# A change to a kernel

A Trainium2 kernel in raw Bass. Each change is traced through the code before it is run; then its result is given, and at the end why.

## The inputs

From the reference program:

~~~python
kernel_name = 'mk_decoder_preln_d1_seqx_r4_d495e4'
~~~

The reference program's inputs, by name, type and shape:

~~~text
x: float32 [2, 1024, 256]
ctx_1024: float32 [2, 154, 256]
fside_Bx16xSxS2_0: float32 [2, 16, 1024, 154]
mask_Bx16xSxS2_bk1: bool [2, 16, 1024, 154]
L0_attn_w_qkv: float32 [256, 768]
L0_attn_w_out: float32 [512, 256]
L0_attn_alpha: float32 [16]
L0_attn_beta: float32 [16]
L0_xattn_Wq: float32 [256, 1024]
L0_xattn_bq: float32 [1024]
L0_xattn_Wk: float32 [256, 1024]
L0_xattn_bk: float32 [1024]
L0_xattn_Wv: float32 [256, 1024]
L0_xattn_bv: float32 [1024]
L0_xattn_Wo: float32 [1024, 256]
L0_xattn_bo: float32 [256]
L0_ffn_gate_w: float32 [8, 256]
L0_ffn_gate_b: float32 [8]
L0_ffn_w1: float32 [8, 256, 352]
L0_ffn_b1: float32 [8, 352]
L0_ffn_w3: float32 [8, 256, 352]
L0_ffn_b3: float32 [8, 352]
L0_ffn_w2: float32 [8, 352, 256]
L0_ffn_b2: float32 [8, 256]
L0_ffn_sw1: float32 [256, 352]
L0_ffn_sb1: float32 [352]
L0_ffn_sw3: float32 [256, 352]
L0_ffn_sb3: float32 [352]
L0_ffn_sw2: float32 [352, 256]
L0_ffn_sb2: float32 [256]
~~~

## The kernel

This version passes the check below.

~~~python
from contextlib import ExitStack
import numpy as np
import concourse.bass as bass
from concourse import mybir
ALU = mybir.AluOpType
ACT = mybir.ActivationFunctionType
AX = mybir.AxisListType
F32 = mybir.dt.float32
U8 = mybir.dt.uint8
I32 = mybir.dt.int32
U32 = mybir.dt.uint32
P = 128
B = 2
S = 1024
D = 256
N = B * S
NT = N // P
NCH = 4
CT = 512
H = 16
SK = 154
HK = 160
PW = 2 * SK
NE = 8
F = 352
MT = [(0, 128), (128, 128), (256, 96)]
BIG = 3.0e38
RG = 17 * P
NS = (2 * N + NE * (P - 1)) // P
XW = D + 1
XROWS = NE * RG + 7 * P
ZROWS = 2 * N + NE * P + 7 * P
class Engine:
    def __init__(self, sem):
        self.sem, self.count, self.items = sem, 0, []
    def do(self, fn, *waits, sig=True):
        self.items.append((waits, fn, sig))
        self.count += sig
        return (self.sem, self.count)
    def dma(self, sem, total, out, in_, *waits):
        self.items.append((waits, lambda e: e.dma_start(out, in_).then_inc(sem, 16), False))
        return (sem, total)
    def wait(self, *waits):
        self.items.append((waits, None, False))
    def play(self, eng):
        seen = {}
        for waits, fn, sig in self.items:
            for sem, value in waits:
                if seen.get(id(sem), 0) < value:
                    eng.wait_ge(sem, value)
                    seen[id(sem)] = value
            if fn is not None:
                ins = fn(eng)
                if sig:
                    ins.then_inc(self.sem, 1)
def decoder(nc, A, xs, zs, out):
    with ExitStack() as ctx:
        def sb(name, shape, dt=F32):
            return ctx.enter_context(nc.sbuf_tensor(name, shape, dt))
        sems = [0]
        def sem():
            sems[0] += 1
            return ctx.enter_context(nc.semaphore(f"s{sems[0]}"))
        pe, dve, act, pool, sp = (Engine(sem()) for _ in range(5))
        banks = [ctx.enter_context(nc.psum_tensor(f"bank{i}", [P, 512], F32)) for i in range(8)]
        freed = [()] * 8
        turn = [0]
        def bank():
            i = turn[0] % 8
            turn[0] += 1
            return i, banks[i], freed[i]
        x = sb("x", [P, NT, D])
        ident = sb("ident", [P, P])
        ones = sb("ones", [P, P])
        cst = sb("cst", [P, 2])
        xn = sb("xn", [P, 4, XW])
        xnT = sb("xnT", [P, 3, 2, CT])
        st = sb("st", [P, 4, 6])
        mv = sb("mv", [P, 4, 2])
        sd = sb("sd", [P, 4])
        rs = sb("rs", [P, 4])
        dec = sb("dec", [P, 2, 2])
        dec2 = sb("dec2", [P, 2, 2])
        carry = sb("carry", [P, 2, 8])
        wq = sb("wq", [P, 2, 1024])
        wo = sb("wo", [P, 8, D])
        bqk = sb("bqk", [P, 2, 8])
        bq8 = sb("bq8", [P, 8])
        boB = sb("boB", [P, D])
        mx = sb("mx", [P, 4, 4, H])
        gw = sb("gw", [P, 2, NE])
        gbB = sb("gbB", [P, NE])
        iot = sb("iot", [P, NE])
        eoff = sb("eoff", [P, NE])
        slot = sb("slot", [P, NS])
        tokid = sb("tokid", [P, NT, 2], I32)
        b13 = sb("b13", [P, 2, 3])
        sw1 = sb("sw1", [P, 2, F])
        sw3 = sb("sw3", [P, 2, F])
        sw2 = sb("sw2", [P, 3, D])
        hA = sb("hA", [P, 256])
        hZ = sb("hZ", [P, 3, 256])
        lg = sb("lg", [P, 4, NE])
        ga = sb("ga", [P, 4, NE])
        gm = sb("gm", [P, 4])
        o1 = sb("o1", [P, NT, NE])
        o2 = sb("o2", [P, NT, NE])
        gt = sb("gt", [P, 4, NE])
        cnt = sb("cnt", [P, 5, NE])
        posf = sb("posf", [P, 2, 4])
        pos = sb("pos", [P, NCH, 2, 4], I32)
        wsel = sb("wsel", [P, 2, NT])
        nti = sb("nti", [P, NE], I32)
        ntf = sb("ntf", [P, NE])
        end = sb("end", [P, NE])
        sei = sb("sei", [P, 2, NS], I32)
        prow = sb("prow", [P, NE], I32)
        KV = sb("KV", [P, 2 * 8 * PW + 2 * 3 * 8 * P])
        kbd = KV[:, 0:4928].rearrange("p (b j n) -> p b j n", b=B, j=8)
        vbd = KV[:, 4928:11072].rearrange("p (b t j n) -> p b t j n", b=B, t=3, j=8)
        eb = KV[:, 0:NE * 960]
        R3 = sb("R3", [P, 6544])
        wqkv = R3[:, 0:1536].rearrange("p (k n) -> p k n", k=2)
        wk = R3[:, 1536:3584].rearrange("p (k n) -> p k n", k=2)
        wv = R3[:, 3584:5632].rearrange("p (k n) -> p k n", k=2)
        fs = R3[:, 0:2 * 2464].rearrange("p (s h k) -> p s h k", s=2, h=H)
        mk = R3[:, 4928:4928 + 2 * 616].bitcast(U8).rearrange("p (s h k) -> p s h k", s=2, h=H)
        sb2B = R3[:, 6160:6416]
        tri = R3[:, 6416:6544]
        ew2 = R3[:, 0:NE * 768]
        wout = sb("wout", [P, 4, D])
        R2 = sb("R2", [P, 5120])
        ctxT = R2[:, 0:616].rearrange("p (k n) -> p k n", k=2)
        ctxV = R2[:, 616:2152].rearrange("p (k b t n) -> p k b t n", k=2, b=B, t=3)
        bvB = R2[:, 2152:3176]
        sel = R2[:, 3176:3688].rearrange("p (j n) -> p j n", j=4)
        selT = R2[:, 3688:4200].rearrange("p (j n) -> p j n", j=4)
        pT = R2[:, 0:3072].rearrange("p (s j t q) -> p s j t q", s=2, j=2, t=3)
        oT = R2[:, 3072:5120].rearrange("p (j q) -> p j q", j=8)
        xsl = R2[:, 0:6 * XW].rearrange("p (s n) -> p s n", s=6)
        xsT = R2[:, 1542:2054].rearrange("p (s k q) -> p s k q", s=2, k=2)
        sA = R2[:, 2054:2758].rearrange("p (s n) -> p s n", s=2)
        sZ = R2[:, 2758:3462].rearrange("p (s n) -> p s n", s=2)
        sT = R2[:, 3462:4230].rearrange("p (s m q) -> p s m q", s=2, m=3)
        cmp_ = R2[:, 4230:4230 + NS * NE].rearrange("p (s n) -> p s n", s=NS)
        se = R2[:, 4542:4542 + 2 * NS].rearrange("p (i s) -> p i s", i=2)
        R1 = sb("R1", [P, 12288])
        qb = R1[:, 0:1024].rearrange("p (k n) -> p k n", k=2)
        kb = R1[:, 1024:2048].rearrange("p (k n) -> p k n", k=2)
        kvb = R1[:, 2048:3072].rearrange("p (k n) -> p k n", k=2)
        runs = [R1[:, a:a + 4096].rearrange("p (w j n) -> p w j n", w=2, j=4) for a in (3072, 8192)]
        tmp = R1[:, 7168:8192]
        den = R2[:, 4200:4712]
        qT = R1[:, 0:2048].rearrange("p (j n) -> p j n", j=8)
        att = R1[:, 2048:12288].rearrange("p (s h k) -> p s h k", s=4, h=H)
        ew13 = R1[:, 0:NE * 1408]
        sY = R1[:, 11264:12288].rearrange("p (s n) -> p s n", s=4)
        zb = R1[:, 0:8192].rearrange("p (c w t n) -> p c w t n", c=NCH, w=2, t=4)
        def load(q, parts, *waits):
            s = sem()
            total = 16 * len(parts)
            for o, i in parts:
                q.dma(s, total, o, i, *waits)
            return (s, total)
        def rows(v, n):
            return v.rearrange("(a n) -> a n", a=1).broadcast_to([P, n])
        xv = A["x"].rearrange("b (t p) d -> p (b t) d", p=P)
        outv = out.rearrange("b (t p) d -> p (b t) d", p=P)
        t_id = load(act, [(ident[:, :], A["ident"]), (cst[:, :], A["cst"])])
        t_ctx = load(act, [(ctxT, A["ctxT"].rearrange("(k p) n -> p k n", p=P)),
                           (bqk[:, :, :], A["bqk"])])
        t_x = [load(sp, [(x[:, i:i + 2, :], xv[:, i:i + 2, :]) for i in (0, 2)])]
        t_wk = load(sp, [(wk, A["L0_xattn_Wk"].rearrange("(k p) n -> p k n", p=P))])
        t_wqkv = load(sp, [(wqkv, A["L0_attn_w_qkv"].rearrange("(k p) n -> p k n", p=P))])
        t_cst = load(act, [(dec[:, :, :], A["decay"]), (sel, A["sel"]), (selT, A["selT"])])
        for c in range(1, NCH):
            t_x.append(load(sp, [(x[:, 4 * c:4 * c + 4, :], xv[:, 4 * c:4 * c + 4, :])]))
        t_ctxV = load(act, [(R2[:, 616:2152].rearrange("p (k n) -> p k n", k=2),
                             A["ctxV"].rearrange("(k p) n -> p k n", p=P)),
                            (bvB, rows(A["L0_xattn_bv"], 1024))])
        t_wv = load(sp, [(wv, A["L0_xattn_Wv"].rearrange("(k p) n -> p k n", p=P))])
        t_wout = load(sp, [(wout[:, :, :], A["L0_attn_w_out"].rearrange("(k p) n -> p k n", p=P))])
        t_wq = load(sp, [(wq[:, :, :], A["L0_xattn_Wq"].rearrange("(k p) n -> p k n", p=P))])
        t_wo = load(sp, [(wo[:, :, :], A["L0_xattn_Wo"].rearrange("(k p) n -> p k n", p=P)),
                         (boB[:, :], rows(A["L0_xattn_bo"], D))])
        t_sm = load(sp, [(gw[:, :, :], A["gateT"]), (gbB[:, :], rows(A["L0_ffn_gate_b"], NE)),
                         (b13[:, :, :], A["b13"]),
                         (iot[:, :], A["iota"]), (eoff[:, :], A["eoff"]),
                         (slot[:, :], A["slot"]), (tokid[:, :, :], A["tokid"]),
                         (sw1[:, :, :], A["L0_ffn_sw1"].rearrange("(k p) n -> p k n", p=P)),
                         (sw3[:, :, :], A["L0_ffn_sw3"].rearrange("(k p) n -> p k n", p=P)),
                         (sw2[:, 0:2, :], A["L0_ffn_sw2"][0:256].rearrange("(k p) n -> p k n", p=P)),
                         (sw2[0:96, 2, :], A["L0_ffn_sw2"][256:352])])
        xs_sem = sem()
        xs_total = [0]
        xp_sem = sem()
        sp.dma(xp_sem, 16, xs[NE * RG:XROWS, :], A["pad"][NE * P:15 * P, :])
        t_kz = pool.do(lambda e: e.memset(kbd, 0.0))
        t_vz = pool.do(lambda e: e.memset(vbd, 0.0))
        t_on = pool.do(lambda e: e.memset(ones[:, :], 1.0))
        t_c0 = pool.do(lambda e: e.memset(cnt[:, 4, :], 0.0))
        xn_free = [()]
        ring = [0]
        xnT_free = [(), (), ()]
        def norm(c, ready):
            for i in range(4):
                t = 4 * c + i
                a = dve.do(lambda e, t=t, i=i: e.bn_stats(st[:, i, :], x[:, t, :]), *ready)
                a = dve.do(lambda e, i=i: e.bn_aggr(mv[:, i, :], st[:, i, :]), a)
            s = act.do(lambda e: e.activation(sd[:, :], mv[:, :, 1], ACT.Sqrt, bias=cst[:, 0:1]), a, t_id)
            r = dve.do(lambda e: e.reciprocal(rs[:, :], sd[:, :]), s)
            for i in range(4):
                t = 4 * c + i
                a = dve.do(lambda e, t=t, i=i: e.tensor_scalar(xn[:, i, 0:D], x[:, t, :], mv[:, i, 0:1],
                                                                rs[:, i:i + 1], ALU.subtract, ALU.mult),
                           r, *xn_free[0])
            xn_free[0] = ()
            return a
        def turned(a):
            r = ring[0] % 3
            ring[0] += 1
            done = []
            for k in range(2):
                n, ps, fr = bank()
                for i in range(4):
                    w = pe.do(lambda e, ps=ps, i=i, k=k: e.transpose(
                        ps[:, i * P:(i + 1) * P], xn[:, i, k * P:(k + 1) * P], ident[:, :]),
                        a, t_id, *fr, sig=(i == 3))
                g = act.do(lambda e, ps=ps, k=k, r=r: e.copy(xnT[:, r, k, :], ps[:, :]), w, *xnT_free[r])
                freed[n] = (g,)
                done.append(g)
            xn_free[0] += (w,)
            return r, tuple(done)
        decayed = []
        def decays():
            t_d = act.do(lambda e: e.activation(dec2[:, :, :], dec[:, :, :], ACT.Exp, scale=-1.0), t_cst)
            t_d = dve.do(lambda e: e.tensor_scalar(dec2[:, :, :], dec2[:, :, :], 1.0, None, ALU.add), t_d)
            t_d = dve.do(lambda e: e.reciprocal(dec2[:, :, :], dec2[:, :, :]), t_d)
            decayed.append(dve.do(lambda e: e.tensor_scalar(dec2[:, :, :], dec2[:, :, :], 1e-8, None, ALU.max), t_d))
        tmp_free = [()]
        den_free = [()]
        run_free = [(), ()]
        chunk_free = [()]
        carried = [None]
        lin = {}
        def scan(c, rT):
            r, xT = rT
            run = runs[c % 2]
            def project(blk):
                n, ps, fr = bank()
                for k in range(2):
                    w = pe.do(lambda e, ps=ps, k=k, blk=blk: e.matmul(
                        ps[:, :], wqkv[:, k, blk * P:(blk + 1) * P], xnT[:, r, k, :],
                        start=(k == 0), stop=(k == 1)), *xT, t_wqkv, *fr, sig=(k == 1))
                return n, ps, w
            tk = {}
            for name, first, buf in (("k", 2, kb), ("q", 0, qb)):
                for blk in range(2):
                    n, ps, w = project(first + blk)
                    act.do(lambda e, ps=ps: e.activation(tmp[:, 0:512], ps[:, :], ACT.Exp), w, *tmp_free[0])
                    e2 = act.do(lambda e, ps=ps: e.activation(tmp[:, 512:1024], ps[:, :], ACT.Relu))
                    freed[n] = (e2,)
                    g = dve.do(lambda e, buf=buf, blk=blk: e.scalar_tensor_tensor(
                        out=buf[:, blk, :], in0=tmp[:, 0:512], scalar=1.0, in1=tmp[:, 512:1024],
                        op0=ALU.min, op1=ALU.add), e2, *chunk_free[0])
                    tmp_free[0] = (g,)
                    tk[name, blk] = g
                    if name == "k":
                        n, ps, w = project(4 + blk)
                        g = dve.do(lambda e, ps=ps, blk=blk: e.tensor_tensor(
                            kvb[:, blk, :], ps[:, :], kb[:, blk, :], ALU.mult), w, g, *chunk_free[0])
                        freed[n] = (g,)
                        tk["kv", blk] = g
            xnT_free[r] = (w,)
            rt = {}
            for blk in range(2):
                for f in range(2):
                    j = 2 * f + blk
                    for w, src in ((0, kb), (1, kvb)):
                        init = 0.0 if c % 2 == 0 else carry[:, w, j:j + 1]
                        more = () if c % 2 == 0 else (carried[0],)
                        rt[w, j] = dve.do(lambda e, w=w, j=j, f=f, blk=blk, src=src, init=init: e.tensor_tensor_scan(
                            run[:, w, j, :], dec2[:, f, blk:blk + 1].broadcast_to([P, CT]), src[:, blk, :], init,
                            ALU.mult, ALU.add), decayed[0], tk["k", blk], tk["kv", blk], *run_free[c % 2], *more)
            more = ()
            if c % 2 == 0:
                carried[0] = dve.do(lambda e: e.tensor_copy(carry[:, :, 0:4], run[:, :, :, CT - 1]), rt[1, 3])
                more = (carried[0],)
            qk = {}
            for w in range(2):
                for j in range(4):
                    eng = pool if w == 1 else dve
                    qk[w, j] = eng.do(lambda e, w=w, j=j: e.tensor_tensor(
                        run[:, w, j, :], run[:, w, j, :], qb[:, j % 2, :], ALU.mult),
                        rt[w, j], tk["q", j % 2], *more)
            chunk_free[0] = (qk[1, 2], qk[1, 3])
            lin[c] = qk
        dens = {}
        shared = {}
        def summed(c):
            run = runs[c % 2]
            qk = lin[c]
            n, ps, fr = bank()
            for j in range(4):
                w = pe.do(lambda e, ps=ps, j=j: e.matmul(ps[:, :], sel[:, j, :], run[:, 0, j, :],
                                                         start=(j == 0), stop=(j == 3)),
                          qk[0, j], t_cst, *fr, sig=(j == 3))
            d = dve.do(lambda e, ps=ps: e.tensor_scalar(den, ps[:, :], 1e-6, None, ALU.max), w, *den_free[0])
            freed[n] = (d,)
            dens[c] = dve.do(lambda e: e.reciprocal(den, den), d)
        def divided(c):
            run = runs[c % 2]
            qk, d = lin[c], dens[c]
            on = shared[c] = []
            for j in range(4):
                n, ps, fr = bank()
                w = pe.do(lambda e, ps=ps, j=j: e.matmul(ps[:, :], selT[:, j, :], den, start=True, stop=True),
                          d, t_cst, *fr)
                g = dve.do(lambda e, ps=ps, j=j: e.tensor_tensor(
                    run[:, 1, j, :], ps[:, :], run[:, 1, j, :], ALU.mult), w, qk[1, j])
                freed[n] = (g,)
                on.append(g)
            den_free[0] = (w,)
        def mixed(c):
            run = runs[c % 2]
            on = shared[c]
            for t in range(4):
                n, ps, fr = bank()
                for j in range(4):
                    w = pe.do(lambda e, ps=ps, j=j, t=t: e.matmul(
                        ps[:, 0:D], run[:, 1, j, t * P:(t + 1) * P], wout[:, j, :],
                        start=(j == 0), stop=(j == 3)), on[j], t_wout, *fr, sig=(j == 3))
                g = dve.do(lambda e, ps=ps, c=c, t=t: e.tensor_tensor(
                    x[:, 4 * c + t, :], ps[:, 0:D], x[:, 4 * c + t, :], ALU.add), w)
                freed[n] = (g,)
            t_x[c] = g
            run_free[c % 2] = (w,)
        kv_done = []
        def keys():
            t_b = dve.do(lambda e: e.tensor_scalar(bq8[:, :], bqk[:, 0, :], 0.125, None, ALU.mult), t_ctx)
            for j in range(8):
                n, ps, fr = bank()
                for k in range(2):
                    w = pe.do(lambda e, ps=ps, k=k, j=j: e.matmul(
                        ps[:, 0:2 * SK], wk[:, k, j * P:(j + 1) * P], ctxT[:, k, :], start=(k == 0), stop=(k == 1)),
                        t_ctx, t_wk, *fr, sig=(k == 1))
                for b in range(B):
                    for r in range(2):
                        half = slice(64 * r, 64 * r + 64)
                        to = kbd[half, b, j, r * SK:(r + 1) * SK]
                        fro = ps[half, b * SK:(b + 1) * SK]
                        by = bqk[half, 1, j:j + 1]
                        if r:
                            t_k2 = dve.do(lambda e, to=to, fro=fro, by=by: e.tensor_scalar(
                                to, fro, by, None, ALU.add), w, t_kz)
                        else:
                            t_k = act.do(lambda e, to=to, fro=fro, by=by: e.activation(
                                to, fro, ACT.Identity, bias=by), w, t_kz)
                freed[n] = (t_k, t_k2)
            kv_done.extend([t_b, t_k, t_k2])
        groups = [(b, *g) for b in range(B) for g in ((0, 0, ((0, 128),)), (1, 0, ((0, 32),)),
                                                      (1, 1, ((32, 64), (64, 128))), (2, 1, ((0, 58),)))]
        def contents(count):
            for b, t, r, spans in [groups.pop(0) for _ in range(count)]:
                n, ps, fr = bank()
                for k in range(2):
                    w = pe.do(lambda e, ps=ps, k=k, b=b, t=t, r=r: e.matmul(
                        ps[:, :], ctxV[:, k, b, t, :],
                        wv[:, k, :].rearrange("p (j r d) -> p j r d", j=8, r=2)[:, :, r, :],
                        start=(k == 0), stop=(k == 1)), t_ctxV, t_wv, *fr, sig=(k == 1))
                for lo, hi in spans:
                    t_v = dve.do(lambda e, ps=ps, b=b, t=t, lo=lo, hi=hi, r=r: e.tensor_tensor(
                        vbd[lo:hi, b, t, :, 64 * r:64 * r + 64],
                        ps[lo:hi, :].rearrange("p (j d) -> p j d", j=8),
                        bvB[lo:hi, :].rearrange("p (j r d) -> p j r d", j=8, r=2)[:, :, r, :], ALU.add), w, t_vz)
                freed[n] = (t_v,)
            kv_done[3:] = [t_v, w]
        fs_sem = [sem() for _ in range(2)]
        mk_sem = [sem() for _ in range(2)]
        mk_free = [(), ()]
        fs_free = [(), ()]
        att_free = [()] * 4
        q_free = [()]
        normed = {}
        probs = {}
        sided = {}
        over = {}
        top = {}
        def queries(u, rT):
            r, xT = rT
            c, cols = u // 2, slice(u % 2 * 256, u % 2 * 256 + 256)
            for t in (2 * u, 2 * u + 1):
                a = pool.do(lambda e, t=t: e.tensor_tensor(x[:, t, :], x[:, t, :], boB[:, :], ALU.add), *xT, t_wo)
            normed[u] = (a,)
            for j in range(8):
                n, ps, fr = bank()
                for k in range(2):
                    w = pe.do(lambda e, ps=ps, k=k, j=j: e.matmul(
                        ps[:, 0:256], wq[:, k, j * P:(j + 1) * P], xnT[:, r, k, cols], start=(k == 0), stop=(k == 1)),
                        *xT, t_wq, *fr, sig=(k == 1))
                g = act.do(lambda e, ps=ps, j=j: e.activation(qT[:, j, :], ps[:, 0:256], ACT.Identity,
                                                              bias=bq8[:, j:j + 1], scale=0.125),
                           w, kv_done[0], *q_free[0])
                freed[n] = (g,)
            xnT_free[r] = (w,)
            return (g,)
        def fetch(t):
            s = t % 2
            sp.dma(fs_sem[s], 0, fs[:, s, :, :], A["fside"][t], *fs_free[s])
        def fetch_mask(t):
            s = t % 2
            sp.dma(mk_sem[s], 0, mk[:, s, :, :], A["mask"][t], *mk_free[s])
        def scores(u, tq):
            for t in (2 * u, 2 * u + 1):
                b, s, a4 = t // 8, t % 2, t % 4
                tf = (fs_sem[s], 16 * (t // 2 + 1))
                for j in range(8):
                    n, ps, fr = bank()
                    w = pe.do(lambda e, ps=ps, j=j, b=b, t=t: e.matmul(
                        ps[:, 0:PW], qT[:, j, (t % 2) * P:(t % 2 + 1) * P], kbd[:, b, j, :], start=True, stop=True),
                        *tq, kv_done[1], kv_done[2], *fr)
                    g = dve.do(lambda e, ps=ps, j=j, s=s, a4=a4: e.tensor_tensor(
                        att[:, a4, 2 * j:2 * j + 2, 0:SK],
                        ps[:, 0:PW].rearrange("p (r k) -> p r k", r=2),
                        fs[:, s, 2 * j:2 * j + 2, :], ALU.mult), w, tf, *att_free[a4])
                    freed[n] = (g,)
                q_free[0] = (w,)
                sided[t] = g
        def masked(t):
            s, a4 = t % 2, t % 4
            over[t] = dve.do(lambda e: e.scalar_tensor_tensor(
                out=att[:, a4, :, 0:SK], in0=mk[:, s, :, :], scalar=-BIG, in1=att[:, a4, :, 0:SK],
                op0=ALU.mult, op1=ALU.add), sided[t], (mk_sem[s], 16 * (t // 2 + 1)))
            fs_free[s] = (sided[t],)
            mk_free[s] = (over[t],)
            if t + 2 < NT:
                fetch(t + 2)
                fetch_mask(t + 2)
        def topped(t):
            a4 = t % 4
            g = dve.do(lambda e: e.tensor_reduce(mx[:, a4, 0, :], att[:, a4, :, 0:SK], AX.X, ALU.max), over[t])
            g = dve.do(lambda e: e.tensor_scalar(mx[:, a4, 1, :], mx[:, a4, 0, :], -1.0e38, -BIG,
                                                 ALU.is_le, ALU.mult), g)
            top[t] = dve.do(lambda e: e.scalar_tensor_tensor(
                out=mx[:, a4, 1, :], in0=mx[:, a4, 1, :], scalar=BIG, in1=mx[:, a4, 0, :],
                op0=ALU.mult, op1=ALU.subtract), g)
        def raised(t, heads):
            a4 = t % 4
            for h in heads:
                probs[t] = act.do(lambda e, h=h: e.activation(
                    att[:, a4, h, 0:SK], att[:, a4, h, 0:SK], ACT.Exp,
                    bias=mx[:, a4, 1, h:h + 1], accum_out=mx[:, a4, 2, h:h + 1]), top[t])
        def scaled(t):
            a4 = t % 4
            e1 = probs[t]
            g = dve.do(lambda e: e.reciprocal(mx[:, a4, 3, :], mx[:, a4, 2, :]), e1)
            probs[t] = pool.do(lambda e: e.tensor_tensor(
                att[:, a4, :, 0:SK], att[:, a4, :, 0:SK],
                mx[:, a4, 3, :].rearrange("p (h a) -> p h a", a=1).broadcast_to([P, H, SK]), ALU.mult), g, e1)
        def softmax(u, more):
            t0, t1 = 2 * u, 2 * u + 1
            masked(t0)
            topped(t0)
            return [lambda: None,
                    lambda: (masked(t1), topped(t1), raised(t0, range(0, 5))),
                    lambda: raised(t0, range(5, 11)),
                    lambda: raised(t0, range(11, 16)),
                    lambda: (more(), scaled(t0), raised(t1, range(0, 8))),
                    lambda: (raised(t1, range(8, 16)), scaled(t1))]
        pT_free = [(), ()]
        oT_free = [()]
        def values(u, between):
            b = u // 4
            oc = []
            pend = None
            def product(jj, s, ev):
                n, ps, fr = bank()
                for i in range(2):
                    for tt, m in enumerate([128, 128, 58]):
                        w2 = pe.do(lambda e, ps=ps, i=i, tt=tt, m=m, jj=jj, s=s: e.matmul(
                            ps[:, i * 256:(i + 1) * 256], vbd[0:m, b, tt, 2 * jj + i, :], pT[0:m, s, i, tt, :],
                            start=(tt == 0), stop=(tt == 2)), *ev, kv_done[3], *fr, sig=(tt == 2))
                pT_free[s] = (w2,)
                g = dve.do(lambda e, ps=ps, jj=jj: e.tensor_copy(
                    oT[:, 2 * jj:2 * jj + 2, :], ps[:, :].rearrange("p (i q) -> p i q", i=2)), w2, *oT_free[0])
                freed[n] = (g,)
                oc.append(g)
            for jj in range(4):
                s = jj % 2
                ev = []
                n2, ps2, fr2 = bank()
                for i in range(2):
                    j = 2 * jj + i
                    n, ps, fr = bank()
                    for tt, (lo, m) in enumerate([(0, 128), (128, 128), (256, 58)]):
                        for q in range(2):
                            a4 = (2 * u + q) % 4
                            o = ps[0:m, (2 * tt + q) * P:(2 * tt + q + 1) * P] if tt < 2 else \
                                ps2[0:m, (2 * i + q) * P:(2 * i + q + 1) * P]
                            w = pe.do(lambda e, o=o, a4=a4, j=j, lo=lo, m=m: e.transpose(
                                o, att[:, a4, 2 * j:2 * j + 2, :].rearrange("p r k -> p (r k)")[:, lo:lo + m],
                                ident[:, :]), probs[2 * u + q], *fr, *fr2, sig=(q == 1))
                        if tt == 1:
                            g = act.do(lambda e, ps=ps, s=s, i=i: e.copy(
                                pT[:, s, i, 0:2, :], ps[:, :].rearrange("p (t q) -> p t q", t=2)), w, *pT_free[s])
                            freed[n] = (g,)
                            ev.append(g)
                g = act.do(lambda e, ps2=ps2, s=s: e.copy(
                    pT[0:58, s, :, 2, :], ps2[0:58, :].rearrange("p (i q) -> p i q", i=2)), w, *pT_free[s])
                freed[n2] = (g,)
                ev.append(g)
                if pend:
                    product(*pend)
                pend = (jj, s, ev)
                if between:
                    between.pop(0)()
            for q in range(2):
                att_free[(2 * u + q) % 4] = (w,)
            product(*pend)
            if between:
                between.pop(0)()
            for q in range(2):
                t = 2 * u + q
                n, ps, fr = bank()
                for j in range(8):
                    w = pe.do(lambda e, ps=ps, j=j, q=q: e.matmul(
                        ps[:, 0:D], oT[:, j, q * P:(q + 1) * P], wo[:, j, :], start=(j == 0), stop=(j == 7)),
                        oc[j // 2], t_wo, *fr, sig=(j == 7))
                g = dve.do(lambda e, ps=ps, t=t: e.tensor_tensor(x[:, t, :], ps[:, 0:D], x[:, t, :], ALU.add),
                           w, *normed[u])
                freed[n] = (g,)
            oT_free[0] = (w,)
            t_x[u // 2] = g
            for part in between:
                part()
        def per_token(v):
            return v.rearrange("p (t a) -> p t a", a=1).broadcast_to([P, 4, NE])
        def per_expert(v):
            return v.rearrange("p (a n) -> p a n", a=1).broadcast_to([P, 4, NE])
        def dstep(fn, *waits):
            return dve.do(fn, (dve.sem, dve.count), *waits)
        x3 = {}
        n3 = {}
        added = {}
        gate_done = {}
        def third(c):
            a = n3[c]
            x3[c] = turned(a)
            for t in range(4 * c, 4 * c + 4):
                a2 = pool.do(lambda e, t=t: e.tensor_tensor(x[:, t, :], x[:, t, :], sb2B, ALU.add), a, t_s2)
            added[c] = (a2,)
        def gate(c):
            r, xT = x3[c]
            n, ps, fr = bank()
            for i in range(4):
                for k in range(2):
                    w = pe.do(lambda e, ps=ps, k=k, i=i: e.matmul(
                        ps[:, NE * i:NE * i + NE], xnT[:, r, k, i * P:(i + 1) * P], gw[:, k, :],
                        start=(k == 0), stop=(k == 1)), *xT, t_sm, *fr, sig=(k == 1))
            p1, p2 = o1[:, 4 * c:4 * c + 4, :], o2[:, 4 * c:4 * c + 4, :]
            lg4 = ps[:, 0:4 * NE].rearrange("p (t n) -> p t n", t=4)
            ids = dve.do(lambda e: e.tensor_copy(xn[:, :, D].bitcast(I32), tokid[:, 4 * c:4 * c + 4, 0]),
                         t_sm, *xn_scattered[0])
            dstep(lambda e: e.tensor_reduce(gm[:, :], lg4, AX.X, ALU.max), w)
            g = dstep(lambda e: e.tensor_tensor(lg[:, :, :], lg4, per_token(gm[:, :]), ALU.subtract))
            freed[n] = (g,)
            w = act.do(lambda e: e.activation(lg[:, :, :], lg[:, :, :], ACT.Exp), g)
            dstep(lambda e: e.tensor_reduce(gm[:, :], lg[:, :, :], AX.X, ALU.add), w)
            dstep(lambda e: e.reciprocal(gm[:, :], gm[:, :]))
            dstep(lambda e: e.tensor_tensor(lg[:, :, :], lg[:, :, :], per_token(gm[:, :]), ALU.mult))
            dstep(lambda e: e.tensor_tensor(ga[:, :, :], lg[:, :, :], per_expert(gbB[:, :]), ALU.add))
            for i, o in enumerate((p1, p2)):
                dstep(lambda e: e.tensor_reduce(gm[:, :], ga[:, :, :], AX.X, ALU.max))
                dstep(lambda e: e.tensor_tensor(gt[:, :, :], ga[:, :, :], per_token(gm[:, :]), ALU.is_ge))
                dstep(lambda e: e.tensor_tensor(gt[:, :, :], gt[:, :, :], per_expert(iot[:, :]), ALU.mult))
                dstep(lambda e: e.tensor_reduce(gm[:, :], gt[:, :, :], AX.X, ALU.max))
                dstep(lambda e, o=o: e.tensor_tensor(o, per_expert(iot[:, :]), per_token(gm[:, :]), ALU.is_equal))
                dstep(lambda e, o=o: e.tensor_tensor(gt[:, :, :], o, lg[:, :, :], ALU.mult))
                dstep(lambda e, i=i: e.tensor_reduce(wsel[:, i, 4 * c:4 * c + 4], gt[:, :, :], AX.X, ALU.add))
                if i == 0:
                    dstep(lambda e, o=o: e.scalar_tensor_tensor(
                        out=ga[:, :, :], in0=o, scalar=-BIG, in1=ga[:, :, :], op0=ALU.mult, op1=ALU.add))
            g = dstep(lambda e: e.tensor_tensor(gt[:, :, :], p1, p2, ALU.add))
            gate_done[c] = (g, ids)
        xn_scattered = [()]
        def placed(c):
            g, ids = gate_done[c]
            n, ps, fr = bank()
            gt2 = gt[:, :, :].rearrange("p t n -> p (t n)")
            pe.do(lambda e, ps=ps: e.matmul(ps[:, 0:32], tri, gt2, start=True, stop=True),
                  g, t_s2, *fr, sig=False)
            w = pe.do(lambda e, ps=ps: e.matmul(ps[:, 32:64], ones[:, :], gt2, start=True, stop=True), t_on)
            dstep(lambda e: e.tensor_copy(cnt[:, 0, :], cnt[:, 4, :]), t_c0)
            for i in range(4):
                dstep(lambda e, i=i, ps=ps: e.tensor_tensor(
                    cnt[:, i + 1, :], ps[:, 32 + NE * i:32 + NE * i + NE], cnt[:, i, :], ALU.add), w)
            p4 = ps[:, 0:32].rearrange("p (t n) -> p t n", t=4)
            g = dstep(lambda e, p4=p4: e.tensor_tensor(ga[:, :, :], p4, cnt[:, 0:4, :], ALU.add))
            freed[n] = (g,)
            dstep(lambda e: e.tensor_tensor(ga[:, :, :], ga[:, :, :], per_expert(eoff[:, :]), ALU.add))
            for i, o in enumerate((o1, o2)):
                dstep(lambda e, o=o: e.tensor_tensor(gt[:, :, :], ga[:, :, :], o[:, 4 * c:4 * c + 4, :], ALU.mult))
                dstep(lambda e, i=i: e.tensor_reduce(posf[:, i, :], gt[:, :, :], AX.X, ALU.add))
            g = dstep(lambda e: e.tensor_copy(pos[:, c, :, :], posf[:, :, :]))
            for k in range(2):
                if k == 1:
                    ids = pool.do(lambda e: e.tensor_copy(xn[:, :, D].bitcast(I32), tokid[:, 4 * c:4 * c + 4, 1]),
                                 (xs_sem, xs_total[0]))
                xs_total[0] += 64
                for i in range(4):
                    pool.items.append(((g, ids), lambda e, i=i, k=k: e.indirect_dma_start(
                        out=xs, out_offset=bass.IndirectOffsetOnAxis(
                            ap=pos[:, c, k, i:i + 1].bitcast(U32), axis=0),
                        in_=xn[:, i, :], in_offset=None).then_inc(xs_sem, 16), False))
            xn_scattered[0] = ((xs_sem, xs_total[0]),)
            xn_free[0] += xn_scattered[0]
        hA_free = [(), ()]
        hZ_free = [(), ()]
        part = {}
        def shared_in(c, half):
            shared_mm(c, half)
            shared_act(c, half)
        def shared_mm(c, half):
            r, xT = x3[c]
            cols = slice(half * 256, half * 256 + 256)
            got = part[c, half] = []
            for m, (lo, mw) in enumerate(MT):
                n, ps, fr = bank()
                for q, wm in enumerate((sw1, sw3)):
                    for k in range(2):
                        w = pe.do(lambda e, ps=ps, k=k, wm=wm, lo=lo, mw=mw, q=q: e.matmul(
                            ps[0:mw, q * 256:q * 256 + 256], wm[:, k, lo:lo + mw], xnT[:, r, k, cols],
                            start=(k == 0), stop=(k == 1)), *xT, t_sm, *fr, sig=(q == 1 and k == 1))
                got.append((n, ps, w))
            xnT_free[r] = (w,)
        def shared_act(c, half):
            zt = []
            for m, (lo, mw) in enumerate(MT):
                n, ps, w = part[c, half][m]
                a = act.do(lambda e, ps=ps, m=m, mw=mw: e.activation(
                    hA[0:mw, :], ps[0:mw, 0:256], ACT.Identity, bias=b13[0:mw, 0, m:m + 1]), w, *hA_free[0])
                g = dve.do(lambda e, ps=ps, m=m, mw=mw: e.scalar_tensor_tensor(
                    out=hZ[0:mw, m, :], in0=ps[0:mw, 256:512], scalar=b13[0:mw, 1, m:m + 1],
                    in1=hA[0:mw, :], op0=ALU.add, op1=ALU.mult), a, *hZ_free[0])
                freed[n] = (g,)
                hA_free[0] = (g,)
                zt.append(act.do(lambda e, m=m, mw=mw: e.activation(
                    hZ[0:mw, m, :], hZ[0:mw, m, :], ACT.Silu), g))
            part[c, half] = zt
        def shared_out(c, half):
            zt = part[c, half]
            for i in range(2):
                t = 4 * c + 2 * half + i
                n, ps, fr = bank()
                for m, (lo, mw) in enumerate(MT):
                    w = pe.do(lambda e, ps=ps, m=m, mw=mw, i=i: e.matmul(
                        ps[:, 0:D], hZ[0:mw, m, i * P:(i + 1) * P], sw2[0:mw, m, :],
                        start=(m == 0), stop=(m == 2)), zt[m], *fr, sig=(m == 2))
                g = dve.do(lambda e, ps=ps, t=t: e.tensor_tensor(x[:, t, :], ps[:, 0:D], x[:, t, :], ALU.add),
                           w, *added[c])
                freed[n] = (g,)
                t_x[c] = g
            hZ_free[0] = (w,)
        a = norm(0, (t_x[0],))
        r0 = turned(a)
        keys()
        decays()
        a = norm(1, (t_x[1],))
        scan(0, r0)
        r1 = turned(a)
        contents(2)
        summed(0)
        a = norm(2, (t_x[2],))
        contents(2)
        divided(0)
        scan(1, r1)
        r2 = turned(a)
        mixed(0)
        summed(1)
        contents(2)
        a = norm(3, (t_x[3],))
        divided(1)
        scan(2, r2)
        r3 = turned(a)
        mixed(1)
        summed(2)
        contents(2)
        a = norm(0, (t_x[0],))
        divided(2)
        scan(3, r3)
        rT = turned(a)
        mixed(2)
        a = norm(1, (t_x[1],))
        summed(3)
        early = run_free[0] + chunk_free[0] + tmp_free[0] + tuple(kv_done)
        q_free[0] = early
        tq = queries(0, rT)
        divided(3)
        t_az = pool.do(lambda e: e.memset(att[:, 0:2, :, SK:HK], 0.0), *early)
        att_free[0:2] = [early + (t_az,)] * 2
        fs_free[:] = [early, early]
        mk_free[:] = [early, early]
        for t in range(2):
            fetch(t)
            fetch_mask(t)
        scores(0, tq)
        for t in range(2):
            masked(t)
            topped(t)
        tq = queries(1, rT)
        mixed(3)
        rN = turned(a)
        for t in range(2):
            raised(t, range(H))
        late = early + run_free[1] + den_free[0]
        t_az = pool.do(lambda e: e.memset(att[:, 2:4, :, SK:HK], 0.0), *late)
        att_free[2:4] = [late + (t_az,)] * 2
        pT_free[:] = [late, late]
        oT_free[0] = late
        t_s2 = load(sp, [(sb2B, rows(A["L0_ffn_sb2"], D)), (tri, A["tri"])], *late)
        fill = {3: (0, 0), 4: (0, 1), 5: (1, 0), 6: (1, 1), 7: (2, 0)}
        for u in range(1, 8):
            scores(u, tq)
            if u == 1:
                scaled(0)
                scaled(1)
            if u % 2 == 0 and u < 6:
                rN = turned(a)
            gating = u >= 3 and u % 2 == 1
            values(u - 1, softmax(u, lambda: gate((u - 3) // 2) if gating else None))
            if u >= 3 and u % 2 == 1:
                placed((u - 3) // 2)
            if u % 2 == 0:
                n3[u // 2 - 1] = norm(u // 2 - 1, (t_x[u // 2 - 1],))
            if u in fill:
                shared_in(*fill[u])
            if u % 2 == 1:
                rT = rN
            if u < 7:
                tq = queries(u + 1, rT)
            if u in fill:
                shared_out(*fill[u])
            if u % 2 == 0:
                third(u // 2 - 1)
            if u in (1, 3):
                a = norm(u // 2 + 2, (t_x[u // 2 + 2],))
        t_r3 = mk_free[0] + mk_free[1]
        values(7, [])
        n3[3] = norm(3, (t_x[3],))
        shared_mm(2, 1)
        third(3)
        shared_act(2, 1)
        gate(3)
        shared_mm(3, 0)
        shared_out(2, 1)
        shared_act(3, 0)
        placed(3)
        shared_out(3, 0)
        late = att_free[3] + oT_free[0] + pT_free[0] + pT_free[1]
        ew_sem, ew2_sem = sem(), sem()
        for ex in range(NE):
            d = ew2_sem
            sp.dma(d, 0, ew2[:, ex * 768:ex * 768 + 512].rearrange("p (k n) -> p k n", k=2),
                   A["L0_ffn_w2"][ex, 0:256].rearrange("(k p) n -> p k n", p=P), *t_r3)
            sp.dma(d, 0, ew2[0:96, ex * 768 + 512:ex * 768 + 768], A["L0_ffn_w2"][ex, 256:352])
        t_ew2 = (ew2_sem, 256)
        sp.dma(ew_sem, 0, eb, A["ebias"].broadcast_to([P, NE * 960]), *late)
        for ex in range(NE):
            for q, wm in enumerate(("L0_ffn_w1", "L0_ffn_w3")):
                sp.dma(ew_sem, 0, ew13[:, ex * 1408 + q * 704:ex * 1408 + q * 704 + 704].rearrange(
                    "p (k n) -> p k n", k=2), A[wm][ex].rearrange("(k p) n -> p k n", p=P))
        t_ew = (ew_sem, 272)
        n_e = cnt[:, 4, :]
        dstep(lambda e: e.tensor_tensor(ntf[:, :], n_e, eoff[:, :], ALU.add))
        t_pr = dstep(lambda e: e.tensor_copy(prow[:, :], ntf[:, :]))
        dstep(lambda e: e.tensor_scalar(ntf[:, :], n_e, 127.0, None, ALU.add))
        dstep(lambda e: e.tensor_copy(nti[:, :], ntf[:, :]))
        dstep(lambda e: e.tensor_single_scalar(nti[:, :], nti[:, :], 7, ALU.logical_shift_right))
        dstep(lambda e: e.tensor_copy(ntf[:, :], nti[:, :]))
        dstep(lambda e: e.tensor_tensor_scan(end[:, :], ones[:, 0:NE], ntf[:, :], 0.0, ALU.mult, ALU.add))
        def by_slot(v):
            return v.rearrange("p (s a) -> p s a", a=1).broadcast_to([P, NS, NE])
        def by_end(v):
            return v.rearrange("p (a n) -> p a n", a=1).broadcast_to([P, NS, NE])
        dstep(lambda e: e.tensor_tensor(cmp_[:, :, :], by_slot(slot[:, :]), by_end(end[:, :]), ALU.is_ge))
        dstep(lambda e: e.tensor_reduce(se[:, 0, :], cmp_[:, :, :], AX.X, ALU.add))
        dstep(lambda e: e.tensor_tensor(cmp_[:, :, :], cmp_[:, :, :], by_end(end[:, :]), ALU.mult))
        dstep(lambda e: e.tensor_reduce(se[:, 1, :], cmp_[:, :, :], AX.X, ALU.max))
        dstep(lambda e: e.tensor_tensor(se[:, 1, :], slot[:, :], se[:, 1, :], ALU.subtract))
        dstep(lambda e: e.tensor_scalar(se[:, 1, :], se[:, 1, :], float(P), None, ALU.mult))
        dstep(lambda e: e.scalar_tensor_tensor(out=se[:, 1, :], in0=se[:, 0, :], scalar=float(RG), in1=se[:, 1, :],
                                               op0=ALU.mult, op1=ALU.add))
        dstep(lambda e: e.tensor_scalar(se[:, 0, :], se[:, 0, :], float(NE - 1), None, ALU.min))
        t_sl = dstep(lambda e: e.tensor_copy(sei[:, :, :], se[:, 0:2, :]))
        shared_in(3, 1)
        shared_out(3, 1)
        def pad(ex):
            def go(e):
                v = e.value_load(prow[0:1, ex:ex + 1], min_val=ex * RG, max_val=ex * RG + N)
                return e.dma_start(xs[bass.ds(v, P), :], A["pad"][ex * P:(ex + 1) * P, :]).then_inc(xp_sem, 16)
            return go
        for ex in range(NE):
            sp.items.append(((t_pr,), pad(ex), False))
        t_xs = (xs_sem, xs_total[0])
        t_xp = (xp_sem, 16 + 16 * NE)
        xl_sem = [sem() for _ in range(6)]
        zr_sem = [sem() for _ in range(4)]
        xsl_free = [late] * 6
        xsT_free = [late] * 2
        sA_free = [late] * 2
        sT_free = [late] * 2
        sY_free = [late] * 4
        w_reg, b_reg = {}, {}
        flip, hid, hidT = {}, {}, {}
        def read(s):
            def go(e):
                v = e.value_load(sei[0:1, 1, s:s + 1], min_val=0, max_val=XROWS - P)
                return e.dma_start(xsl[:, s % 6, :], xs[bass.ds(v, P), :]).then_inc(xl_sem[s % 6], 16)
            sp.items.append(((t_sl, t_xs, t_xp, *xsl_free[s % 6]), go, False))
        def rows_turned(s):
            i2 = s % 2
            n, ps, fr = bank()
            for k in range(2):
                w = pe.do(lambda e, ps=ps, k=k: e.transpose(ps[:, k * P:(k + 1) * P],
                                                            xsl[:, s % 6, k * P:(k + 1) * P], ident[:, :]),
                          (xl_sem[s % 6], 16 * (s // 6 + 1)), *fr, sig=(k == 1))
            g = act.do(lambda e, ps=ps: e.copy(xsT[:, i2, :, :], ps[:, 0:256].rearrange("p (k q) -> p k q", k=2)),
                       w, *xsT_free[i2])
            freed[n] = (g,)
            flip[s] = g
        def hidden(s):
            i2 = s % 2
            def pick(e):
                w_reg[s] = e.value_load(sei[0:1, 0, s:s + 1], min_val=0, max_val=NE - 1)
            def pickb(e):
                b_reg[s] = e.value_load(sei[0:1, 0, s:s + 1], min_val=0, max_val=NE - 1)
            pe.items.append(((t_sl,), pick, False))
            dve.items.append(((t_sl,), pickb, False))
            ws = []
            for q in range(2):
                n, ps, fr = bank()
                for k in range(2):
                    w = pe.do(lambda e, ps=ps, k=k, q=q: e.matmul(
                        ps[:, 0:F], xsT[:, i2, k, :], ew13[:, bass.ds(w_reg[s] * 1408 + q * 704 + k * F, F)],
                        start=(k == 0), stop=(k == 1)), flip[s], t_ew, *fr, sig=(k == 1))
                ws.append((n, ps, w))
            xsT_free[i2] = (w,)
            n, ps, w = ws[0]
            a = dve.do(lambda e, ps=ps: e.tensor_tensor(sA[:, i2, :], ps[:, 0:F], eb[:, bass.ds(b_reg[s] * 960, F)],
                                                        ALU.add), w, t_ew, *sA_free[i2])
            freed[n] = (a,)
            n, ps, w = ws[1]
            z = dve.do(lambda e, ps=ps: e.tensor_tensor(sZ[:, i2, :], ps[:, 0:F],
                                                        eb[:, bass.ds(b_reg[s] * 960 + F, F)], ALU.add), w)
            freed[n] = (z,)
            z = dve.do(lambda e: e.tensor_tensor(sZ[:, i2, :], sZ[:, i2, :], sA[:, i2, :], ALU.mult), a, z)
            hid[s] = act.do(lambda e: e.activation(sZ[:, i2, :], sZ[:, i2, :], ACT.Silu), z)
        def hidden_turned(s):
            i2 = s % 2
            n, ps, fr = bank()
            for m, (lo, mw) in enumerate(MT):
                w = pe.do(lambda e, ps=ps, m=m, lo=lo, mw=mw: e.transpose(
                    ps[0:mw, m * P:(m + 1) * P], sZ[:, i2, lo:lo + mw], ident[:, :]), hid[s], *fr, sig=(m == 2))
            sA_free[i2] = (w,)
            act.do(lambda e, ps=ps: e.copy(sT[:, i2, 0:2, :], ps[:, 0:256].rearrange("p (m q) -> p m q", m=2)),
                   w, *sT_free[i2])
            g = act.do(lambda e, ps=ps: e.copy(sT[0:96, i2, 2, :], ps[0:96, 256:384]))
            freed[n] = (g,)
            hidT[s] = g
        def results(s):
            i2 = s % 2
            n, ps, fr = bank()
            for m, (lo, mw) in enumerate(MT):
                w = pe.do(lambda e, ps=ps, m=m, mw=mw: e.matmul(
                    ps[:, 0:D], sT[0:mw, i2, m, :], ew2[0:mw, bass.ds(w_reg[s] * 768 + m * D, D)],
                    start=(m == 0), stop=(m == 2)), hidT[s], t_ew2, *fr, sig=(m == 2))
            sT_free[i2] = (w,)
            g = dve.do(lambda e, ps=ps: e.tensor_tensor(sY[:, s % 4, :], ps[:, 0:D],
                                                        eb[:, bass.ds(b_reg[s] * 960 + 2 * F, D)], ALU.add),
                       w, *sY_free[s % 4])
            freed[n] = (g,)
            pool.items.append(((g,), lambda e: e.indirect_dma_start(
                out=zs, out_offset=bass.IndirectOffsetOnAxis(ap=xsl[:, s % 6, D:D + 1].bitcast(U32), axis=0),
                in_=sY[:, s % 4, :], in_offset=None).then_inc(zr_sem[s % 4], 16), False))
            done = (zr_sem[s % 4], 16 * (s // 4 + 1))
            sY_free[s % 4] = (done,)
            xsl_free[s % 6] = (done,)
            return w
        for s in range(4):
            read(s)
        rows_turned(0)
        for s in range(NS + 2):
            if s + 1 < NS:
                rows_turned(s + 1)
            if s < NS:
                hidden(s)
            if 1 <= s <= NS:
                hidden_turned(s - 1)
            if s >= 2:
                w = results(s - 2)
            if s + 4 < NS:
                read(s + 4)
        all_z = tuple((zr_sem[i], 16 * len(range(i, NS, 4))) for i in range(4))
        zv = zs[0:2 * N, :].rearrange("(w c t p) n -> p c w t n", w=2, c=NCH, p=P)
        o_sem = sem()
        for c in (0, 3, 1, 2):
            zc = sem()
            for k in range(2):
                sp.dma(zc, 32, zb[:, c, k, :, :], zv[:, c, k, :, :], w, *all_z)
            if c == 3:
                g = t_x[c]
                for k in range(2):
                    for i in range(4):
                        t = 4 * c + i
                        a = act.do(lambda e, t=t, k=k, i=i, c=c: e.activation(
                            zb[:, c, k, i, :], zb[:, c, k, i, :], ACT.Copy, scale=wsel[:, k, t:t + 1]), (zc, 32))
                    g = pool.do(lambda e, k=k, c=c: e.tensor_tensor(
                        x[:, 4 * c:4 * c + 4, :], zb[:, c, k, :, :], x[:, 4 * c:4 * c + 4, :], ALU.add), a, g)
                last = g
                continue
            for i in range(4):
                t = 4 * c + i
                for k in range(2):
                    g = dve.do(lambda e, t=t, k=k, i=i, c=c: e.scalar_tensor_tensor(
                        out=x[:, t, :], in0=zb[:, c, k, i, :], scalar=wsel[:, k, t:t + 1], in1=x[:, t, :],
                        op0=ALU.mult, op1=ALU.add), (zc, 32), *([(dve.sem, dve.count)] if k else [t_x[c]]))
            act.dma(o_sem, 0, outv[:, 4 * c:4 * c + 4, :], x[:, 4 * c:4 * c + 4, :], g)
        sp.dma(o_sem, 0, outv[:, 12:16, :], x[:, 12:16, :], last)
        act.wait((o_sem, 16 * NCH))
        block = ctx.enter_context(nc.Block())
        @block.sync
        def _(eng):
            sp.play(eng)
        @block.scalar
        def _(eng):
            act.play(eng)
        @block.gpsimd
        def _(eng):
            pool.play(eng)
        @block.vector
        def _(eng):
            dve.play(eng)
        @block.tensor
        def _(eng):
            pe.play(eng)
def layout(inputs):
    a = {k: np.ascontiguousarray(v) for k, v in inputs.items()}
    o = {k: a[k] for k in ("x", "L0_attn_w_qkv", "L0_attn_w_out", "L0_xattn_Wq", "L0_xattn_Wk", "L0_xattn_Wv",
                           "L0_xattn_Wo", "L0_xattn_bv", "L0_xattn_bo", "L0_ffn_gate_b", "L0_ffn_w1", "L0_ffn_w3",
                           "L0_ffn_w2", "L0_ffn_sw1", "L0_ffn_sw3", "L0_ffn_sw2", "L0_ffn_sb2")}
    ctx = a["ctx_1024"]
    o["ctxT"] = np.ascontiguousarray(ctx.reshape(B * SK, D).T)
    cv = np.zeros((D, B, 3, P), ctx.dtype)
    for b in range(B):
        t = ctx[b].T
        cv[:, b, 0, :] = t[:, 0:128]
        cv[:, b, 1, 0:26] = t[:, 128:154]
        cv[:, b, 1, 32:128] = t[:, 0:96]
        cv[:, b, 2, 0:58] = t[:, 96:154]
    o["ctxV"] = cv.reshape(D, B * 3 * P)
    o["fside"] = np.ascontiguousarray(
        a["fside_Bx16xSxS2_0"].reshape(B, H, 8, P, SK).transpose(0, 2, 3, 1, 4)).reshape(NT, P, H, SK)
    o["mask"] = np.ascontiguousarray(
        a["mask_Bx16xSxS2_bk1"].reshape(B, H, 8, P, SK).transpose(0, 2, 3, 1, 4)).reshape(NT, P, H, SK)
    ab = np.stack([a["L0_attn_alpha"], a["L0_attn_beta"]])
    o["decay"] = np.ascontiguousarray(np.repeat(ab, 16, axis=1).reshape(2, 2, P).transpose(2, 0, 1))
    bqk = np.stack([a["L0_xattn_bq"], a["L0_xattn_bk"]])
    o["bqk"] = np.ascontiguousarray(bqk.reshape(2, 8, P).transpose(2, 0, 1))
    o["gateT"] = np.ascontiguousarray(a["L0_ffn_gate_w"].T.reshape(2, P, NE).transpose(1, 0, 2))
    b13 = np.zeros((2, 384), np.float32)
    b13[0, 0:F], b13[1, 0:F] = a["L0_ffn_sb1"], a["L0_ffn_sb3"]
    o["b13"] = np.ascontiguousarray(b13.reshape(2, 3, P).transpose(2, 0, 1))
    sel = np.zeros((P, 4, P), np.float32)
    for j in range(4):
        for p in range(P):
            sel[p, j, 8 * j + p // 16::32] = 1.0
    o["sel"] = sel
    o["selT"] = np.ascontiguousarray(sel.transpose(2, 1, 0)) * np.float32(0.25)
    o["ident"] = np.eye(P, dtype=np.float32)
    o["cst"] = np.full((P, 2), 1e-5, np.float32)
    o["tri"] = np.triu(np.ones((P, P), np.float32), 1)
    o["eoff"] = np.tile(np.arange(NE).astype(np.float32) * RG, (P, 1))
    o["slot"] = np.tile(np.arange(NS).astype(np.float32), (P, 1))
    tok = np.arange(N, dtype=np.int32).reshape(NT, P).T
    o["tokid"] = np.ascontiguousarray(np.stack([tok, tok + N], 2))
    pad = np.zeros((15 * P, XW), np.float32)
    pad.view(np.int32)[:, D] = 2 * N + np.arange(15 * P, dtype=np.int32)
    o["pad"] = pad
    bias = np.zeros((NE, 960), np.float32)
    bias[:, 0:F], bias[:, F:2 * F], bias[:, 2 * F:] = a["L0_ffn_b1"], a["L0_ffn_b3"], a["L0_ffn_b2"]
    o["ebias"] = bias.reshape(1, NE * 960)
    o["iota"] = np.tile(np.arange(8, 0, -1).astype(np.float32), (P, 1))
    return o
def kernel(**inputs):
    import concourse.bacc as _bacc
    from concourse.bass_utils import run_bass_kernel_spmd as _run
    nc = _bacc.Bacc("TRN2", target_bir_lowering=False, num_devices=1)
    arrays, aps = {}, {}
    for name, a in layout(inputs).items():
        arrays[f"in_{name}_dram"] = a
        aps[name] = nc.dram_tensor(f"in_{name}_dram", a.shape, mybir.dt.from_np(a.dtype), kind="ExternalInput").ap()
    out = nc.dram_tensor("out_0_dram", (B, S, D), F32, kind="ExternalOutput").ap()
    xs = nc.dram_tensor("xs_dram", (XROWS, XW), F32, kind="Internal").ap()
    zs = nc.dram_tensor("zs_dram", (ZROWS, D), F32, kind="Internal").ap()
    decoder(nc, aps, xs, zs, out)
    r = _run(nc, [arrays], core_ids=[0])
    return r.results[0]["out_0_dram"]
~~~

## The check

Each version is built for the chip and then run in the instruction-level simulator with its race detector on. The run must end, and the outputs must be finite and agree with the reference within bounds. A version can fail by a data race, a semaphore race, a deadlock, NaN or inf, wrong values, a read of memory that it has not written, or a refusal by the build. The simulator fills memory that was never written with NaN and refuses most reads of bytes that still belong to an earlier tile.

## Change 1, to the kernel above

~~~diff
--- before.py
+++ after.py
@@ -708,10 +708,11 @@
             masked(t)
             topped(t)
         tq = queries(1, rT)
+        raised(0, range(H))
         mixed(3)
         rN = turned(a)
-        for t in range(2):
-            raised(t, range(H))
+        raised(1, range(H))
+        scaled(0)
         late = early + run_free[1] + den_free[0]
         t_az = pool.do(lambda e: e.memset(att[:, 2:4, :, SK:HK], 0.0), *late)
         att_free[2:4] = [late + (t_az,)] * 2
@@ -722,7 +723,6 @@
         for u in range(1, 8):
             scores(u, tq)
             if u == 1:
-                scaled(0)
                 scaled(1)
             if u % 2 == 0 and u < 6:
                 rN = turned(a)
@@ -749,13 +749,11 @@
         n3[3] = norm(3, (t_x[3],))
         shared_mm(2, 1)
         third(3)
+        gate(3)
+        placed(3)
         shared_act(2, 1)
-        gate(3)
         shared_mm(3, 0)
         shared_out(2, 1)
-        shared_act(3, 0)
-        placed(3)
-        shared_out(3, 0)
         late = att_free[3] + oT_free[0] + pT_free[0] + pT_free[1]
         ew_sem, ew2_sem = sem(), sem()
         for ex in range(NE):
@@ -792,6 +790,8 @@
                                                op0=ALU.mult, op1=ALU.add))
         dstep(lambda e: e.tensor_scalar(se[:, 0, :], se[:, 0, :], float(NE - 1), None, ALU.min))
         t_sl = dstep(lambda e: e.tensor_copy(sei[:, :, :], se[:, 0:2, :]))
+        shared_act(3, 0)
+        shared_out(3, 0)
         shared_in(3, 1)
         shared_out(3, 1)
         def pad(ex):
~~~

### Trace

1. Hunks.
- H1: `raised(0)` moves ahead of `mixed(3)`; `raised(1)` stays behind `turned(a)`; `scaled(0)` follows it. ACT, DVE and Pool order; `att`, `mx`. No `bank()` call moves.
- H2: `scaled(0)` leaves the u=1 trip.
- H3: `gate(3)`, `placed(3)` move ahead of `shared_act(2, 1)`; `shared_act(3, 0)`, `shared_out(3, 0)` leave. Bank ring, `freed`, `lg`, `ga`, `gt`, `cnt`, `xn`, `xs_sem`.
- H4: those two calls follow `t_sl`. Banks, `hA`, `hZ`, `t_x[3]`.

2. H1, `raised(0)`. It waits on `top[0]`, a DVE token from `topped(0)`, issued earlier. Can ACT stall on something behind it? The DVE work ahead of `topped(0)` needs `scores(0)`, `queries(0)` and the fetches, all earlier on ACT. `mixed(3)` has no ACT instruction, so only the `turned` copies now sit between `raised(0)` and `raised(1)`. They touch `xnT` and banks, not `att`. No cycle.

3. `scaled(0)`. The DVE reciprocal waits `probs[0]`, the last Exp of tile 0, and writes `mx[:, 0, 3, :]`. The Pool multiply waits `g, e1` and writes `att[:, 0, :, 0:SK]`. It now precedes the memset of `att[:, 2:4, :, SK:HK]`: disjoint slots. `values(0)` reads `probs[0]`, still the Pool token. `scores(1)` writes slots 2 and 3 only. Closed by `g, e1`.

4. H3, bank ring. Let b be `turn` at `shared_mm(2, 1)`.
- Old: mm(2,1) b..b+2, `third` b+3,b+4, act(2,1), gate b+5, mm(3,0) b+6..b+8, out(2,1) b+9,b+10, act(3,0), placed b+11, out(3,0) b+12,b+13.
- New: mm(2,1) b..b+2, `third` b+3,b+4, gate b+5, placed b+6, act(2,1) sets `freed` of b..b+2, mm(3,0) b+7,b+8,b+9, out(2,1) b+10,b+11, act(3,0) sets `freed` of b+7..b+9, out(3,0) b+12,b+13, mm(3,1) b+14,b+15,b+16.

Is a held bank taken again before its `freed[n] = (g,)` is set? Bank b returns at b+8, in `shared_mm(3, 0)`, after `shared_act(2, 1)`. Bank b+7 returns at b+15, after `shared_act(3, 0)`. Between `shared_out(2, 1)` and `t_sl` there are only DMAs and `dstep` calls, with no `bank()`. The reuses b+11, b+12 (ACT copies of `turned`), b+13 (gate's subtract) and b+14 (placed's add into `ga`) all see fresh tokens. The ring holds.

5. `placed(3)` directly behind `gate(3)`. The `tri` matmul waits `g`, the last `dstep` of gate writing `gt`, and `t_s2`. DVE rewrites `gt` only after the `cnt` steps that wait `w`, the `ones` matmul, issued after the `tri` one. The Trainium skill, "TensorE: Matmul & The Clock Gate", states that matmuls finish in program order, so `w` covers both reads. The `ids` copy into `xn[:, :, D]` waits `xn_scattered[0]` from `placed(2)`, unchanged. The scatter waits `g, ids`, later on DVE than the `norm(3)` writes and behind a `dstep` chain. On Pool the scatters follow `third(3)`'s adds as before.

6. Deadlock? PE: mm(2,1), transposes, gate matmuls, placed matmuls (wait for DVE gate), mm(3,0). DVE: gate, placed, then act(2,1). Gate needs PE's gate matmuls and ACT's Exp; ACT runs the `turned` copies, then Exp, then act(2,1). mm(3,0) at b+8 waits for act(2,1)'s `g`, which needs only mm(2,1) and ACT's `a`. Every wait names a token issued earlier.

7. `hA`, `hZ`. Order stays act(2,1), out(2,1), act(3,0), out(3,0), act(3,1), out(3,1). `hZ_free[0]` is set by out(2,1) before act(3,0) reads it, and by out(3,0) before act(3,1). `hA_free[0]` chains likewise. `part[3, 0]` still holds the matmul triples when act(3,0) runs. `xnT` slot of `x3[3]` is not rewritten afterwards.

8. H4, the slot `dstep` chain now runs earlier on DVE. It reads `cnt[:, 4, :]`, written by `placed(3)`; the first `dstep` waits the full DVE count. `cmp_` is `R2[:, 4230:4542]` (NS = 5112 // 128 = 39, 39·8 = 312) and `se` is 4542:4620. These overlap `oT` (3072:5120), read by PE in the `wo` matmuls of `values(7)`. Is that read ordered before the write? In `values(7)` the DVE add into `x` waits `w`, the last `wo` matmul, and the chain follows that add by `dstep`. `tri` and `sb2B` are `R3[:, 6160:6544]`, above `ew2` (0:6144). `late` keeps its four members, all set in `values(7)`. The moved blocks use `hA`, `hZ`, `sw2`, `b13`, `x`, none inside R1, R2, R3 or KV.

9. `x` tiles 12, 13: out(3,0) waits `w, *added[3]`. `t_x[3]` ends at out(3,1), DVE's later add, which the final Pool add waits on. `t_x[2]` is unchanged.

10. Weighing. No fault was found. The riskiest access is the mm(3,1) write at b+15 into a bank held by mm(3,0) across the slot chain, closed by `freed[n] = (g,)` in `shared_act(3, 0)`, issued before it. The arithmetic is unchanged, so the version should pass.

Verdict before the run: it passes the check (chance of passing: 90 in 100).

### Result

The version passed the check.

## Why change 1 passed

A near version failed with a data race:

~~~text
PsumBankConflict: PSUM bank conflict (core 0): Activation READ(bank1) and the earlier PE WRITE(bank1) both use PSUM bank 1, partitions 0-31, and nothing orders them: the earlier instruction is PE instruction #1382 and engine Activation is only synchronized with PE instructions through #1372.
Prior Instruction I-7214 :  PE Matmult out=[dt.float32@bank1_set:[[512, 96], [1, 256]]] in=[dt.float32@xnT_set+2560:[[3072, 128], [1, 256]], dt.float32@sw1_set+608:[[704, 128], [1, 96]]] start_tensor_calc=False stop_tensor_calc=True tile_size=(128, 128) tile_position=(0, 0) 
[cut]
~~~

From that version to this one:

~~~diff
--- before.py
+++ after.py
@@ -751,7 +751,7 @@
         third(3)
         gate(3)
-        shared_mm(3, 0)
         placed(3)
         shared_act(2, 1)
+        shared_mm(3, 0)
         shared_out(2, 1)
         late = att_free[3] + oT_free[0] + pT_free[0] + pT_free[1]
~~~

The exposed place is the eight-bank ring. `shared_mm` takes three banks and sets no `freed[n]`; only `shared_act` does, with `freed[n] = (g,)`. The rule comes from the code: `bank()` hands out `freed[i]` as it stands, so a held bank must not come round before its `shared_act` call.

With b the turn at `shared_mm(2, 1)`, `third(3)` takes b+3 and b+4, `gate(3)` b+5, `placed(3)` b+6. `shared_act(2, 1)` follows, then `shared_mm(3, 0)` takes b+7 to b+9, and its b+8 write waits on the fresh token. The kernel before the change had the same protection.

The near version called `shared_mm(3, 0)` directly after `gate(3)`. It took b+6 to b+8, so block m=2 landed on bank b with a stale token. `placed(3)` then took b+9, the still-held bank b+1, in the same way; moving the call cures both, and the message reports the first. I-7214 fits: 96 partitions, `sw1_set+608` = 352 + 256 (k=1, lo=256), `xnT_set+2560` = 2·1024 + 512 (slot 2, k=1, half 0). There are 465 `bank()` calls before `shared_mm(2, 1)`, and 465 % 8 = 1, so bank b is `bank1`; ACT's next read of it is the m=0 `Identity` of `shared_act(2, 1)`. The distance from #1372 to #1382 matches 4 + 4 + 2 matmuls after the last gate matmul.

The Trainium skill, "PSUM — Partial Sum Buffer", states that two engines on one bank and quadrant at once raise a collision error; on a chip this is not run.

The trace in hindsight. Step 4 decided it: "Bank b returns at b+8, in `shared_mm(3, 0)`, after `shared_act(2, 1)`" is the order the near version broke. Its ring counts recount correctly, as do NS = 39 and the ranges 4230:4542 and 4542:4620 in step 8.

Step 2 says `scores(0)`, `queries(0)` and the fetches are "all earlier on ACT". Of these, only `queries(0)` issues ACT instructions; `scores(0)` runs on PE and DVE, the fetches on SP. Its finding of no cycle stands. Step 5 places `g, ids` on DVE, but for k=1 `ids` is a Pool copy; `g` alone gives the order after `norm(3)`. Step 6 says act(2,1)'s `g` needs only mm(2,1) and `a`; it also waits `hZ_free[0]` from `shared_out(2, 0)`, an earlier token, so no deadlock follows.

Step 10 ranked the b+15 write as riskiest; the near version failed at b+8. The pass settles the race and deadlock questions for the simulator only.

To carry over. When calls are reordered in a kernel with a rotating PSUM bank ring whose release token is set in a later function, number every `bank()` call. Check that each eighth-later reuse comes after the call that sets `freed[n]` for that bank.
